# A change to a kernel

A Trainium2 kernel in raw Bass. Each change is traced through the code before it is run; then its result is given, and at the end why.

## The inputs

From the reference program:

~~~python
kernel_name = 'mk_adj_preln_d4_adj_r2_574c8e'
~~~

The reference program's inputs, by name, type and shape:

~~~text
x: float32 [4096, 128]
adj: float32 [4096, 4096]
L0_gnn_W: float32 [128, 128]
L0_gnn_a: float32 [64]
L1_gnn_W_self: float32 [128, 128]
L1_gnn_W_neigh: float32 [128, 128]
L2_gnn_W_msg: float32 [128, 128]
L2_gnn_b_msg: float32 [128]
L2_gnn_W_ih: float32 [384, 128]
L2_gnn_W_hh: float32 [384, 128]
L2_gnn_b_ih: float32 [384]
L2_gnn_b_hh: float32 [384]
L3_gnn_embed: float32 [128, 128]
L3_gnn_layer: float32 [256, 128]
L3_gnn_embed_bias: float32 [128]
L3_gnn_layer_bias: float32 [128]
~~~

## The kernel

This version passes the check below. Parts that the changes do not touch are left out, as marked.

~~~python
import concourse.bass as bass
from concourse import mybir
from contextlib import ExitStack
P = 128
N = 4096
D = 128
NT = N // P
TG = 4
NG = NT // TG
GW = TG * P
HEADS = 4
HD = D // HEADS
SPLIT = 1024.0
# ... lines 14 to 17 left out
WIDE_SPREAD = 8.0
PIECE_T = NT // 2
PIECE = PIECE_T * P
NPIECE = 2 * NT
ONE_FP8 = float(0x38)
# ... lines 23 to 28 stand in the diff
OPW = HI + LO
CHUNKS = N // GW
TURNS_START, TURNS_ROWS, TURNS_MASK, TURNS_LOGITS, TURNS_OUT, TURNS_OPERAND = 3, 11, 3, 3, 4, 7
TURNS_HEAD = 4 + TURNS_LOGITS * CHUNKS + 5 + TURNS_OUT * CHUNKS + 1
TURNS_TILE = TURNS_MASK * CHUNKS + HEADS * TURNS_HEAD
# ... lines 34 to 36 left out
UNITS = ((0, 1), (2, 3), (4, 5), (6,), (7,))
# ... lines 38 to 40 left out
M_SELF, M_NEIGH, M_MSG, M_HR, M_HZ, M_HN, M_EMB, M_TOP, M_BOT = range(9)
NM = 9
M_IH = NM
N_RAW = (NM + 3) * D
R_EMB, R_LAY = 0, D
R_COL = 2 * D
N_ROWS = R_COL + 8
W_TOP = 4096.0
def build_graph_stack(nc, x_rows, adj_pieces, proj, consts0, matrices, vectors, p1_rows, out_rows):
    fp32, fp16, u8, u32 = mybir.dt.float32, mybir.dt.float16, mybir.dt.uint8, mybir.dt.uint32
# ... lines 51 to 53 left out
    AX = mybir.AxisListType
    import math
    SCALE = 1.0 / math.sqrt(HD)
    with ExitStack() as ctx:
        def sb(name, shape, dt):
            return ctx.enter_context(nc.sbuf_tensor(name, shape, dt))
        def sem(name):
            return ctx.enter_context(nc.semaphore(name))
        adj = sb("adj", [P, NT, NT, P], u8)
        x = sb("x", [P, NT, D], fp32)
        hs_a = sb("hs_a", [P, NT, 2, D], fp16)
        region_op = sb("region_op", [P, NT * OPW], fp16)
        region_st = sb("region_st", [P, WORK], fp32)
        ident = sb("ident", [P, D], fp32)
        ident16 = sb("ident16", [P, D], fp16)
        rowbuf = sb("rowbuf", [P, TG * HI], fp32)
        hT = sb("hT", [P, GW], fp32)
        w = sb("w", [P, NT, HEADS], fp32)
        deg = sb("deg", [P, NT], fp32)
# ... lines 73 to 75 left out
        rs = sb("rs", [P, NT], fp32)
        small = sb("small", [P, 80 + D + 44], fp32)
# ... lines 78 to 93 left out
        w_ih = take_words(3 * D)
        vec = take_words(N_ROWS)
        w16 = take_words(NM * D).bitcast(fp16).rearrange("p (a m d) -> p a m d", a=2, m=NM)
        scr = take_words(240)
# ... lines 98 to 102 left out
        raw = region_st[:, raw0:raw0 + N_RAW].rearrange("p (m d) -> p m d", d=D)
        magnitude = region_st[:, raw0 + N_RAW:raw0 + N_RAW + NM * D].rearrange("p (m d) -> p m d", d=D)
# ... lines 105 to 114 left out
        junk = w[:].rearrange("p t h -> p (t h)")
        junk8 = junk.bitcast(u8)
        b3e, b3l = vec[:, R_EMB:R_EMB + D], vec[:, R_LAY:R_LAY + D]
        b_msg = vec[:, R_COL:R_COL + 1]
        b_ih, b_hh = vec[:, R_COL + 1:R_COL + 4], vec[:, R_COL + 4:R_COL + 7]
# ... lines 120 to 123 left out
        def tile(v, t):
            return v[:, t * D:(t + 1) * D]
# ... lines 126 to 133 left out
        Z_ONLY, H_ONLY, BOTH = (0, 1), (1, 2), (0, 2)
        def pair(i, part):
            return scr[:, 4 * (i + part[0]):4 * (i + part[1])]
        dve_junk = small[:, 80:208].bitcast(u8)
        STEPS_2 = 59
        y2e, y2l, brz, b_hn = scr[:, 158:159], scr[:, 159:160], scr[:, 160:162], scr[:, 162:163]
        w_scale, w_unscale = scr[:, 172:181], scr[:, 181:190]
# ... lines 141 to 153 stand in the diff
        logits = early[:, 0:N]
        outs = early[:, N:N + HD]
        hT_all = region_st[:, 0:N]
        gen = region_st[:, N:]
        gw, wa = gen[:, 0:2 * D + 2 * HEADS], gen[:, 264:272]
# ... lines 159 to 162 left out
        a16, gxn, wa_wide = hT[:, 0:GW // 2].bitcast(fp16), hT[:, GW // 2:GW // 2 + D], hT[:, GW // 2 + D:GW]
        acc = ctx.enter_context(nc.psum_tensor("acc", [P, 8, GW], fp32))
        agg = acc[:, 0:2, :]
        bank = [acc[:, i, :] for i in range(8)]
        tr16 = bank[2].bitcast(fp16).rearrange("p (a n) -> p a n", a=2)
        S = {n: sem(n) for n in (
# ... lines 169 to 175 stand in the diff
            "msg_full", "msg_ready", "gates_full", "rz_ready", "t_ready", "n_ready", "u_ready", "uT_full",
            "relu_ready", "row16hi_ready", "row16_ready", "ssh_ready", "x3_ready", "h3_tr", "h3T_ready", "emb_full", "top_full", "p1_ready", "p1_out",
            "sqa3_ready", "ssa3_ready", "na3_ready", "tha3_in", "tha3_out", "ssc3_ready", "nz3_ready", "v3_ready", "sse3_ready",
            "ne3_ready", "sse3_half", "ln3_in", "ln3_out", "th3_in", "th3_out",
# ... lines 180 to 186 stand in the diff
        def tile_of(g, t):
            return bass.ds(g * TG + t, 1)
        def group_of(g):
            return bass.ds(g * TG, TG)
        class Steps:
            def __init__(self, eng, s):
                self.eng, self.s, self.base, self.g, self.per, self.k = eng, s, 0, 0, 0, 0
            def loop(self, g, per):
                self.g, self.per, self.k = g, per, 0
            def end(self, trips):
                assert self.k == self.per, (self.k, self.per)
                self.base += trips * self.per
                self.g, self.per, self.k = 0, 0, 0
            def step(self, ins):
                ins.then_inc(self.s, 1)
                self.k += 1
                if not self.per:
                    self.base, self.k = self.base + 1, 0
            def settle(self):
                self.eng.wait_ge(self.s, self.base + self.g * self.per + self.k)
            def link(self, ins):
                self.step(ins)
# ... lines 209 to 221 stand in the diff
            general = sp.value_load(flag, min_val=0, max_val=1)
            with sp.If(general > 0):
                sp.wait_ge(S["c1_in"], 16)
                sp.wait_ge(S["c2_in"], 16)
                sp.dma_start(x[:], x_rows).then_inc(S["gen_in"], 16)
                sp.dma_start(gw, proj).then_inc(S["gen_in"], 16)
                sp.wait_ge(S["gen_in"], 32)
                sp.sem_inc(S["turn"], 1)
                sp.wait_ge(S["turn"], TURN_END)
                sp.dma_start(raw.rearrange("p m d -> p (m d)"), matrices).then_inc(S["gen_in"], 16)
                sp.dma_start(vec, vectors).then_inc(S["gen_in"], 16)
                sp.wait_ge(S["gen_in"], 64)
                sp.sem_inc(S["turn"], 1)
            sp.sem_inc(S["p1_out"], 16)
            with sp.Fori(0, NG) as g:
                sp.wait_ge(S["p1_ready"], g + 1)
                sp.dma_start(p1_rows[:, group_of(g), :], tiles(p1_sb)).then_inc(S["p1_out"], 16)
            sp.wait_ge(S["p1_out"], 16 * NG + 16)
            sp.wait_ge(S["agg_full"], 2 * NG)
            def fetch_p1(u):
                g0, n = UNITS[u][0], len(UNITS[u])
                if u >= 2:
                    sp.wait_ge(S["v3_ready"], (UNITS[u - 2][-1] + 1) * TG)
# ... lines 245 to 247 left out
            def store(t0, t1, count):
                sp.wait_ge(S["x4_ready"], count)
                sp.dma_start(out_rows[:, t0:t1, :], x[:, t0:t1, :]).then_inc(S["out_done"], 16)
# ... lines 251 to 259 left out
            sp.wait_ge(S["out_done"], 16 * (NG + 1))
        @block.vector
        def _(dve):
            v = nc.vector
            me = Steps(dve, S["dve_step"])
            def copy(dst, src):
                return v.tensor_scalar(dst, src, 1.0, None, ALU.mult)
            def anchor():
                v.memset(small[:, 50:51], 0.0)
            def statistics(g):
# ... lines 270 to 278 left out
                v.tensor_scalar(rs[:, group_of(g)].rearrange("p (t a) -> p t a", a=1), mv[:, :, 1:2], EPS_LN,
                                1.0 / SPLIT ** 2, ALU.add, ALU.mult).then_inc(S["ve_ready"], 1)
            def normalised(g, dst, steps=True):
                for t in range(TG):
                    last = v.tensor_scalar(dst(t), x[:, tile_of(g, t), :].rearrange("p a d -> p (a d)"),
                                           mean[:, tile_of(g, t)],
                                           rs[:, tile_of(g, t)], ALU.subtract, ALU.mult)
                    if steps and t < TG - 1:
                        me.step(last)
                return last
# ... lines 289 to 300 stand in the diff
                    dve.wait_ge(S["sq0_ready"], g - EARLY + 1)
                sums_b = sums.rearrange("p (t a) -> p t a", a=1).to_broadcast([P, TG, D])
                v.scalar_tensor_tensor(xn_early[:, g % EARLY, :, :], sums_b, -1.0 / D, rows, ALU.mult,
                                       ALU.add).then_inc(S["xn0_ready"], 1)
            def projected(g):
                dve.wait_ge(S["xp_full"], g + 1)
                for half in range(2):
                    b = bank[2 + g % 2 * 2 + half][:, 0:2 * (D + HEADS)].rearrange("p (t c) -> p t c", c=D + HEADS)
                    t0 = g * TG + 2 * half
                    me.step(copy(w[:, t0:t0 + 2, :], b[:, :, D:D + HEADS]))
                    last = copy(xp[:, t0:t0 + 2, :], b[:, :, 0:D])
# ... lines 312 to 320 stand in the diff
                if g == 0:
                    dve.wait_ge(S["proj_in"], 16)
                    me.step(copy(pwa[:, 0:D], pw[:, 0:D]))
                    me.step(v.tensor_tensor_reduce(out=junk, in0=pw[:, D:2 * D], in1=pw[:, D:2 * D], scale=1.0, scalar=0.0,
                                                   op0=ALU.mult, op1=ALU.add, accum_out=ext[:, 8:9]))
                    dve.wait_ge(S["wa_full"], 1)
# ... lines 327 to 348 stand in the diff
            def weighted(g):
                y = xp[:, g * TG:(g + 1) * TG, :]
                yh = y.rearrange("p t (h d) -> p (t h) d", d=HD)
                wb = w_rs[:, g * TG:(g + 1) * TG, :].rearrange("p t h -> p (t h)")
                wb = wb.rearrange("p (c a) -> p c a", a=1).to_broadcast([P, TG * HEADS, HD])
                v.tensor_tensor(yh, yh, wb, ALU.mult).then_inc(S["y_ready"], 1)
            def operand_low(g):
                dve.wait_ge(S["y_ready"], g + 1)
                dve.wait_ge(S["hi0_ready"], g + 1)
                v.tensor_tensor(op0[:, g * TG:(g + 1) * TG, HI:HI + D], xp[:, g * TG:(g + 1) * TG, :],
                                op0[:, g * TG:(g + 1) * TG, 0:D], ALU.subtract).then_inc(S["op0_ready"], 1)
            weighted(0)
            dve.wait_ge(S["whi_ready"], 1)
            v.tensor_tensor(op0[:, :, HI + D:OPW], w[:], op0[:, :, D:D + HEADS], ALU.subtract).then_inc(S["wlo_ready"], 1)
            for g in range(NG):
# ... lines 364 to 387 stand in the diff
                                        1e-12, None, ALU.max))
                me.link(v.reciprocal(rden, rden))
                num = sums[:, :, 0:D].rearrange("p t (h d) -> p t h d", d=HD)
                rb = rden.rearrange("p (t h a) -> p t h a", h=HEADS, a=1).to_broadcast([P, TG, HEADS, HD])
                v.tensor_tensor(xn.rearrange("p t (h d) -> p t h d", d=HD), num, rb, ALU.mult).then_inc(S["acc_read"], 1)
# ... lines 393 to 398 stand in the diff
            def high_operand(g, count, xnew):
                dve.wait_ge(S["rs_ready"], g + count + 1)
                normalised(g, lambda t: xnew[:, t, :]).then_inc(S["xnew_ready"], 1)
            def low_operand(g, count, xnew, hs):
                dve.wait_ge(S["hi_ready"], g + count + 1)
                dve.wait_ge(S["xnew_ready"], g + count + 1)
# ... lines 405 to 415 stand in the diff
                def row_of(v3, i):
                    return v3[:, bass.ds(i, 1), :].rearrange("p a d -> p (a d)")
                def tile_statistics(i, at, scale):
# ... lines 419 to 425 left out
                    v.tensor_scalar(grs, gmv[:, 1:2], EPS_LN, scale, ALU.add, ALU.mult).then_inc(turn, 1)
                    dve.wait_ge(turn, at + 4)
                    v.tensor_scalar(gxn, row_of(x, i), gmv[:, 0:1], grs, ALU.subtract, ALU.mult).then_inc(turn, 1)
                dve.wait_ge(turn, 2)
                copy(wa, bank[0][:, 0:2 * HEADS]).then_inc(turn, 1)
                with dve.Fori(0, NT) as i:
# ... lines 432 to 436 left out
                    copy(tile(pT, 0), bank[0][:, 0:D]).then_inc(turn, 1)
                    dve.wait_ge(turn, at + 8)
                    copy(hT_all[:, bass.ds(i * D, D)], tile(pT, 0)).then_inc(turn, 1)
                    dve.wait_ge(turn, at + 10)
                    copy(row_of(xp, i), bank[1][:, 0:D]).then_inc(turn, 1)
                with dve.Fori(0, NT) as i:
# ... lines 443 to 451 left out
                    for h in range(HEADS):
                        k = at + (CHUNKS * TURNS_MASK + h * TURNS_HEAD)
                        dve.wait_ge(turn, k)
                        copy(wa_wide, wa[:, h:h + 1].to_broadcast([P, D])).then_inc(turn, 1)
                        dve.wait_ge(turn, k + 1)
                        copy(tile(pT, 0), hT_all[:, bass.ds(i * D, D)]).then_inc(turn, 1)
                        dve.wait_ge(turn, k + 3)
                        copy(s_dst, bank[1][:, 0:1]).then_inc(turn, 1)
                        for c in range(CHUNKS):
# ... lines 461 to 463 left out
                            v.tensor_scalar(lc, bank[2], s_dst, SCALE, ALU.add, ALU.mult).then_inc(turn, 1)
# ... lines 465 to 469 left out
                        v.tensor_reduce(gmax, logits, AX.X, ALU.max).then_inc(turn, 1)
# ... lines 471 to 473 left out
                        v.reciprocal(gden, gden).then_inc(turn, 1)
                        dve.wait_ge(turn, k + 4)
                        v.memset(outs, 0.0).then_inc(turn, 1)
                        for c in range(CHUNKS):
                            kc = k + (5 + c * TURNS_OUT)
                            dve.wait_ge(turn, kc + 1)
                            copy(pT, bank[3]).then_inc(turn, 1)
# ... lines 481 to 485 left out
                with dve.Fori(0, NT) as i:
                    at = i * TURNS_OPERAND + TURN_OPERAND
                    tile_statistics(i, at, 1.0 / SPLIT ** 2)
                    hi = hs_a[:, bass.ds(i, 1), 0, :].rearrange("p a d -> p (a d)")
                    lo = hs_a[:, bass.ds(i, 1), 1, :].rearrange("p a d -> p (a d)")
                    dve.wait_ge(turn, at + 5)
                    v.tensor_scalar(hi, gxn, 0.0, None, ALU.max).then_inc(turn, 1)
# ... lines 493 to 532 stand in the diff
                v.scalar_tensor_tensor(aT16[:, 1, :], src, 1.0 / SPLIT, aT16[:, 0, :], ALU.mult,
                                       ALU.subtract).then_inc(S["aT_ready"], 1)
            with dve.Fori(0, NG) as g:
                me.loop(g, TG + 1 + 2 * TG + 1 + (TG - 1))
# ... lines 537 to 605 left out
            def layer2(a, b, c):
                A, B, E = a is not None, b is not None, c is not None
# ... lines 608 to 618 left out
                part = BOTH if B and E else H_ONLY if B else Z_ONLY
# ... lines 620 to 674 left out
            def layer3(u):
                groups = UNITS[u]
                n, g0, g1 = len(groups), groups[0], groups[-1]
                cols = TG * n
# ... lines 679 to 747 left out
                for t0 in range(0, cols, 2 if last_unit else TG):
                    t1 = t0 + (2 if last_unit else TG)
# ... lines 750 to 763 left out
        def _(pool):
            q = nc.gpsimd
            def power(dst, src, half):
                return q.tensor_tensor(dst, src, half, ALU.pow)
            def fetch(it):
# ... lines 769 to 799 stand in the diff
                for first, per in ((TURN_ROWS, TURNS_ROWS), (TURN_OPERAND, TURNS_OPERAND)):
                    with pool.Fori(0, NT) as i:
                        pool.wait_ge(S["turn"], i * per + (first + 3))
                        power(grs, grs, mhalf[:, 0:1]).then_inc(S["turn"], 1)
                pool.wait_ge(S["turn"], TURN_END + 1)
            with pool.Fori(0, NG) as g:
                inverse_deviation(g, NG)
            def norm_h(g):
                pool.wait_ge(S["ssh_ready"], g + 1)
                power(col4(NE_H), col4(SSH), phalf).then_inc(S["nrmh_ready"], 1)
            def norm_e(g, count):
                pool.wait_ge(S["sqe_ready"], g + count + 1)
                power(col4(NE_E), col4(SSE), phalf).then_inc(S["nrme_ready"], 1)
            def norm_z(g):
                pool.wait_ge(S["sqz_ready"], g + 1)
                power(col4(NE_Z), col4(SSZ), phalf).then_inc(S["nrmz_ready"], 1)
# ... lines 816 to 826 left out
            for u, groups in enumerate(UNITS):
# ... lines 828 to 830 left out
                power(c3(NA3, n), c3(SSA3, n), phalf_wide).then_inc(S["na3_ready"], 1)
                pool.wait_ge(S["ssc3_ready"], u + 1)
                power(c3(NZ3, n), c3(SSC3, n), phalf_wide).then_inc(S["nz3_ready"], 1)
                pool.wait_ge(S["sse3_ready"], u + 1)
                power(c3(NE3, n), c3(SSE3, n), phalf_wide).then_inc(S["ne3_ready"], 1)
        @block.scalar
        def _(act):
            a = nc.scalar
            def square_rows(g):
                act.wait_ge(S["xn0_ready"], g + 1)
                if g >= 2:
                    act.wait_ge(S["sq0_ready"], g - 1)
                for t in range(TG):
                    last = a.activation(tile(square_junk, g % 2 * TG + t), xn_early[:, g % EARLY, t, :], ACT.Square,
                                        accum_out=rs[:, g * TG + t:g * TG + t + 1])
# ... lines 846 to 854 left out
            act.wait_ge(S["shift_ready"], 1)
            wf = w[:].rearrange("p t h -> p (t h)")
            a.activation(wf, wf, ACT.Exp, bias=log_split, scale=SCALE).then_inc(S["w_ready"], 1)
            act.wait_ge(S["w_ready"], 1)
            a.copy(op0[:, :, D:D + HEADS], w[:]).then_inc(S["whi_ready"], 1)
            with act.Fori(0, NG) as g:
                act.wait_ge(S["y_ready"], g + 1)
                a.copy(op0[:, group_of(g), 0:D], xp[:, group_of(g), :]).then_inc(S["hi0_ready"], 1)
# ... lines 863 to 870 left out
            def high_aggregate(g, cnt, square):
# ... lines 872 to 875 left out
                a.activation(aT16[:, 0, :], src, ACT.Copy, scale=1.0 / SPLIT).then_inc(S["aThi_ready"], 1)
# ... lines 877 to 880 left out
            def logarithms(part, n):
                act.wait_ge(S["ln_in"], n)
                a.activation(pair(LNP, part), pair(CL, part), ACT.Ln, bias=1.0)
                a.activation(pair(LNM, part), pair(CL, part), ACT.Ln, bias=1.0, scale=-1.0).then_inc(S["ln_out"], 1)
# ... lines 885 to 887 left out
            act.wait_ge(S["flag_ready"], 1)
            general = act.value_load(flag, min_val=0, max_val=1)
            with act.If(general > 0):
                with act.Fori(0, NT) as i:
                    for h in range(HEADS):
                        k = CHUNKS * TURNS_MASK + h * TURNS_HEAD + 4 + CHUNKS * TURNS_LOGITS + 2
# ... lines 894 to 899 stand in the diff
                high_part(g, NG, tiles(dT), hs_b, ACT.Relu)
            def layer2(s, b, c):
                A, B, E = s is not None, b is not None, c is not None
                if A:
                    if not (isinstance(s, int) and s == 0):
# ... lines 905 to 910 left out
                if A:
                    act.wait_ge(S["msg_full"], s + 1)
                    a.activation(msgT, bank[6], ACT.Relu, bias=b_msg, scale=w_unscale[:, M_MSG:M_MSG + 1]).then_inc(S["msg_ready"], 1)
# ... lines 914 to 916 left out
                if B:
# ... lines 918 to 920 left out
                    square_sums(lambda t: tile(dT, t), col4(SSH), 1.0 / SPLIT).then_inc(S["ssh_ready"], 1)
                if A:
                    act.wait_ge(S["gates_full"], s + 1)
                    a.activation(rT, bank[4], ACT.Sigmoid, bias=brz[:, 0:1], scale=w_unsplit[:, M_HR:M_HR + 1])
                    a.activation(zT, bank[5], ACT.Sigmoid, bias=brz[:, 1:2], scale=w_unsplit[:, M_HZ:M_HZ + 1]).then_inc(S["rz_ready"], 1)
# ... lines 926 to 928 left out
                if A:
                    act.wait_ge(S["t_ready"], s + 1)
                    a.activation(rT, rT, ACT.Tanh, bias=b_ih[:, 2:3]).then_inc(S["n_ready"], 1)
                if B or E:
                    logarithms(BOTH if B and E else H_ONLY if B else Z_ONLY, b + 1 if B else NG + 1)
                if B:
                    act.wait_ge(S["emb_full"], b + 1)
                    square_sums(lambda t: tile(bank[3], t), col4(SSE), w_unsplit[:, M_EMB:M_EMB + 1]).then_inc(S["sqe_ready"], 1)
                    act.wait_ge(S["top_full"], b + 1)
                    act.wait_ge(S["p1_out"], b * 16 + 16)
                    a.activation(p1_sb, bank[4], ACT.Copy, scale=w_unsplit[:, M_TOP:M_TOP + 1]).then_inc(S["p1_ready"], 1)
# ... lines 940 to 958 left out
            def layer3(u):
                groups = UNITS[u]
# ... lines 961 to 972 left out
                for t in range(TG * n):
# ... lines 974 to 976 left out
                    last = a.activation(tile(junk8, t % TG), tile(v_rows, t), ACT.Square,
                                        accum_out=w_ih[:, 8 * SSE3 + t:8 * SSE3 + t + 1])
# ... lines 979 to 983 left out
                a.activation(c3(LNM3, n), c3(CLIP3, n), ACT.Ln, bias=1.0, scale=-1.0).then_inc(S["ln3_out"], 1)
# ... lines 985 to 989 left out
        def _(pe):
            mm = nc.tensor.matmul
            adj8 = adj[:].bitcast(fp8)
# ... lines 993 to 1005 left out
            def early_projection(g):
# ... lines 1007 to 1009 left out
                for t in range(TG):
                    half, s = t // 2, (t % 2) * (D + HEADS)
# ... lines 1012 to 1015 left out
            mm(bank[7][:, 0:HEADS], pw[:, D:2 * D], pw[:, 2 * D:2 * D + HEADS], start=True, stop=True).then_inc(S["wa_full"], 1)
            pe.wait_ge(S["c0_in"], 16)
            for g in range(NG):
                early_transposes(g)
                if g == 1:
                    pe.wait_ge(S["pwa_ready"], 1)
# ... lines 1022 to 1032 stand in the diff
                pe.wait_ge(adj_in[it], 16)
            for g in range(NG):
                pe.wait_ge(S["op0_ready"], g + 1)
                for it in range(FIRST_TILES):
                    if g == 0:
                        tile_is_in(it)
# ... lines 1039 to 1049 stand in the diff
                        last = nc.tensor.transpose(tr16[:, part, t * D:(t + 1) * D], src(part, t), ident16[:])
                return last
            def rows_times(srcT, m, dst):
                for t in range(TG):
                    for part, other in ((0, 0), (0, 1), (1, 0)):
                        last = mm(tile(dst, t), srcT[:, part, t * D:(t + 1) * D], w16[:, other, m, :],
# ... lines 1056 to 1061 left out
            def own_transposes(s):
                c = s % NG
                if s == 0:
                    pe.wait_ge(S["w16_ready"], 1)
                hs = hs_a if s < NG else hs_b
                split_transposes(lambda part, t: hs[:, c * TG + t, part, :]).then_inc(S["pre_tr"], 1)
            def own_self(s):
# ... lines 1069 to 1071 left out
                else:
                    pe.wait_ge(S["w16_ready"], 1)
                rows_times(hT16, M_SELF, bank[4]).then_inc(S["l1_self"], 1)
            def neighbours(s):
# ... lines 1076 to 1104 left out
            def new_transposes(s):
                pe.wait_ge(S["row16_ready"], s - NG + 1)
                split_transposes(lambda part, t: row16[:, part, t, :]).then_inc(S["h3_tr"], 1)
# ... lines 1108 to 1139 left out
            own = {1: {50: own_transposes, 60: own_self}, 2: {62: own_transposes}, 3: {}}
            after = {1: {8: neighbours},
                     2: {1: hidden_gates, 6: message, 11: message_gates},
                     3: {}}
# ... lines 1144 to 1150 stand in the diff
                                       18: (bottom, FOURTH + 1), 19: (bottom, FOURTH + 2)},
                          FOURTH + 4: {28: (norms, FOURTH + 3), 34: (bottom, FOURTH + 3)}}
            def aggregate(s, first, end):
                layer, c = s // NG + 1, s % NG
                hs = hs_b if layer == 2 else hs_a
                if s == THIRD and first == 0:
                    pe.wait_ge(S["t_ready"], NG)
                elif s == FOURTH and first == 0:
                    pe.wait_ge(S["x3_ready"], NG)
                elif s > FOURTH and first == 0:
                    pe.wait_ge(S["aT_ready"], s - 3)
                elif s >= 2 and first == 0:
                    pe.wait_ge(S["aT_ready"], s - 1)
                dst = (bank[BANKS_3[c % 4]] if layer == 3 else agg[:, s % 2, :]).rearrange("p (a b) -> p a b", a=TG)
                for k in range(first, end):
                    jt, part = k // 2, k % 2
                    if k in ball_steps.get(s, {}):
                        step, group = ball_steps[s][k]
# ... lines 1169 to 1197 stand in the diff
                mm(bank[0][:, 0:2 * HEADS], gw[:, D:2 * D], gw[:, 2 * D:2 * D + 2 * HEADS], start=True, stop=True).then_inc(turn, 1)
                with pe.Fori(0, NT) as i:
                    at = i * TURNS_ROWS + TURN_ROWS
                    pe.wait_ge(turn, at + 6)
                    nc.tensor.transpose(bank[0][:, 0:D], gxn, ident[:]).then_inc(turn, 1)
                    pe.wait_ge(turn, at + 9)
                    mm(bank[1][:, 0:D], tile(pT, 0), gw[:, 0:D], start=True, stop=True).then_inc(turn, 1)
                with pe.Fori(0, NT) as i:
# ... lines 1206 to 1211 left out
                    for h in range(HEADS):
# ... lines 1213 to 1216 left out
                        for c in range(CHUNKS):
                            pe.wait_ge(turn, at + (k + 4 + c * TURNS_LOGITS))
                            mm(bank[2], wa_wide, hT_all[:, c * GW:(c + 1) * GW], start=True, stop=True).then_inc(turn, 1)
                        k += 4 + CHUNKS * TURNS_LOGITS + 5
                        for c in range(CHUNKS):
                            pe.wait_ge(turn, at + (k + c * TURNS_OUT))
                            transposes(lambda t: logits[:, (c * TG + t) * P:(c * TG + t + 1) * P], bank[3]).then_inc(turn, 1)
                            pe.wait_ge(turn, at + (k + c * TURNS_OUT + 2))
                            for t in range(TG):
                                last = mm(bank[4][:, 0:HD], tile(pT, t), xp[:, c * TG + t, h * HD:(h + 1) * HD],
# ... lines 1227 to 1235 stand in the diff
            aggregate(SECOND, 0, 40)
            aggregate(THIRD, 0, 11)
            aggregate(FIRST, 36, 40)
            aggregate(THIRD, 11, 26)
            new_transposes(FIRST - 1)
# ... lines 1241 to 1289 left out
~~~

## The check

Each version is built for the chip and then run in the instruction-level simulator with its race detector on. The run must end, and the outputs must be finite and agree with the reference within bounds. A version can fail by a data race, a semaphore race, a deadlock, NaN or inf, wrong values, a read of memory that it has not written, or a refusal by the build. The simulator fills memory that was never written with NaN and refuses most reads of bytes that still belong to an earlier tile.

## Change 1, to the kernel above

~~~diff
--- before.py
+++ after.py
@@ -23,6 +23,8 @@
 WORK = 3 * PIECE
 AHEAD = 12
 EARLY = 3
+PIECES = ((0, 1), (1, 2), (2, 4), (4, 6), (6, 8))
+BATCHES = ((0, 4), (4, 7), (7, 8))
 FIRST_TILES = 4
 HI = D + HEADS + 1
 LO = D + HEADS
@@ -141,13 +143,14 @@
         w_unsplit = scr[:, 190:199]
         ih_scale = scr[:, 208:210]
         mhalf, phalf = small[:, 4:8], small[:, 8:12]
-        mhalf_wide = mhalf[:, 0:1].to_broadcast([P, NT // 2])
         top, topall = small[:, 232:241], small[:, 241:250]
+        floor = scr[:, 199:208]
         ext, extall = small[:, 211:220], small[:, 220:229]
         log_split = small[:, 28:29]
         w_rs = small[:, 80:208].rearrange("p (t h) -> p t h", h=HEADS)
         rden = small[:, 32:48]
         ones_col = small[:, 48:49]
+        ones_row = hT[0:4, 0:P]
         odd, wide = small[:, 208:209], small[:, 209:210]
         flag = small[0:1, 210:211].bitcast(mybir.dt.int32)
         st = small[:, 52:76].rearrange("p (t s) -> p t s", s=6)
@@ -169,7 +172,7 @@
             "proj_in", "c0_in", "c1_in", "c2_in",
             "consts_set", "dve_step", "act_step", "pool_step",
             "ve_ready", "rs_ready", "st_free", "wa_full", "wa_done", "xn0_ready", "tr0_full", "hT0_ready", "xp_full", "xp_read",
-            "sq0_ready", "var0_ready", "rs0_ready", "pwa_ready", "ext_ready", "extall_ready", "spread_ready", "spreadall_ready", "shift_ready", "w_ready", "whi_ready", "wlo_ready", "y_ready", "hi0_ready", "op0_ready",
+            "sq0_ready", "var0_ready", "rs0_ready", "pwa_ready", "ext_ready", "gen_step", "extT_full", "diag_ready", "extall_ready", "spread_ready", "spreadall_ready", "shift_ready", "w_ready", "whi_ready", "wlo_ready", "y_ready", "hi0_ready", "op0_ready",
             "acc_full", "acc_read", "xnew_ready", "hi_ready", "hs_ready",
             "top_ready", "topall_ready", "w16_ready", "odd_ready", "odd_sum", "flag_ready", "turn", "gen_in",
             "pre_tr", "pre_hT", "agg_full", "aThi_ready", "aT_ready", "l1_self", "l1_neigh",
@@ -180,7 +183,7 @@
             "nrmh_ready", "nrme_ready", "nrmz_ready", "sqe_ready", "sqz_ready", "ln_in", "ln_out", "th_in", "th_out", "tha_in", "tha_out",
             "z_ready", "coef_ready", "zs_ready", "bhi_ready", "norms_full", "ssa_ready", "ssc_ready", "p2_full", "v_ready",
             "x4_ready", "out_done")}
-        x_in = [sem(f"x_in{g}") for g in range(NG)]
+        x_in = [sem(f"x_in{i}") for i in range(len(PIECES))]
         p1_in3 = [sem(f"p1_in{u}") for u in range(len(UNITS))]
         adj_in = [sem(f"adj_in{it}") for it in range(NT)]
         block = ctx.enter_context(nc.Block())
@@ -209,13 +212,14 @@
                 self.settle()
         @block.sync
         def _(sp):
-            def fetch_x(g):
-                sp.dma_start(x[:, g * TG:(g + 1) * TG, :], x_rows[:, g * TG:(g + 1) * TG, :]).then_inc(x_in[g], 16)
+            def fetch_x(i):
+                t0, t1 = PIECES[i][0] * TG, PIECES[i][1] * TG
+                sp.dma_start(x[:, t0:t1, :], x_rows[:, t0:t1, :]).then_inc(x_in[i], 16)
             fetch_x(0)
+            sp.dma_start(ident[:], consts0).then_inc(S["c0_in"], 16)
             sp.dma_start(pw, proj).then_inc(S["proj_in"], 16)
-            sp.dma_start(ident[:], consts0).then_inc(S["c0_in"], 16)
-            for g in range(1, NG):
-                fetch_x(g)
+            for i in range(1, len(PIECES)):
+                fetch_x(i)
             sp.dma_start(raw.rearrange("p m d -> p (m d)"), matrices).then_inc(S["c1_in"], 16)
             sp.dma_start(vec, vectors).then_inc(S["c2_in"], 16)
             sp.wait_ge(S["flag_ready"], 1)
@@ -289,12 +293,13 @@
             v.memset(mhalf, -0.5)
             v.memset(ones_col, 1.0)
             v.memset(log_split, math.log(SPLIT))
+            v.memset(ones_row, 1.0)
             me.link(v.memset(phalf, 0.5))
             v.memset(small[:, 49:50], 0.0).then_inc(S["consts_set"], 1)
             def centred(g):
                 sums = mean[:, g * TG:(g + 1) * TG]
                 rows = x[:, g * TG:(g + 1) * TG, :]
-                dve.wait_ge(x_in[g], 16)
+                dve.wait_ge(x_in[[lo <= g < hi for lo, hi in PIECES].index(True)], 16)
                 me.link(v.tensor_reduce(sums, rows, AX.X, ALU.add))
                 if g >= EARLY:
                     dve.wait_ge(S["tr0_full"], g - EARLY + 1)
@@ -312,9 +317,9 @@
                     if half == 0:
                         me.step(last)
                 last.then_inc(S["xp_read"], 1)
-            def variances(half, groups):
-                dve.wait_ge(S["sq0_ready"], groups)
-                cols = rs[:, half * NT // 2:(half + 1) * NT // 2]
+            def variances(i):
+                dve.wait_ge(S["sq0_ready"], BATCHES[i][1])
+                cols = rs[:, BATCHES[i][0] * TG:BATCHES[i][1] * TG]
                 v.tensor_scalar(cols, cols, 1.0 / D, EPS_LN, ALU.mult, ALU.add).then_inc(S["var0_ready"], 1)
             for g in range(NG):
                 centred(g)
@@ -327,22 +332,27 @@
                     me.link(copy(pwa[:, D:D + HEADS], bank[7][:, 0:HEADS]))
                     v.memset(small[:, 50:51], 0.0).then_inc(S["pwa_ready"], 1)
                 if g == 5:
-                    variances(0, NG // 2)
+                    variances(0)
                 if g >= 2:
                     projected(g - 2)
-            variances(1, NG)
+            variances(1)
             projected(NG - 2)
+            variances(2)
             projected(NG - 1)
             dve.wait_ge(S["xp_read"], NG)
-            dve.wait_ge(S["rs0_ready"], 2)
+            dve.wait_ge(S["rs0_ready"], len(BATCHES))
             rs_b = rs[:].rearrange("p (t a) -> p t a", a=1).to_broadcast([P, NT, HEADS])
             me.link(v.tensor_tensor(w[:], w[:], rs_b, ALU.mult))
             v.tensor_reduce(ext[:, 0:4], w[:].rearrange("p t h -> p h t"), AX.X, ALU.max).then_inc(S["ext_ready"], 1)
             me.link(v.tensor_reduce(ext[:, 4:8], w[:].rearrange("p t h -> p h t"), AX.X, ALU.min))
             v.tensor_scalar(ext[:, 4:8], ext[:, 4:8], -1.0, None, ALU.mult).then_inc(S["spread_ready"], 1)
             me.step(v.memset(op0[:, :, D + HEADS:HI], 1.0))
+            dve.wait_ge(S["extT_full"], 1)
+            me.link(v.tensor_reduce(rden[0:4, 0:1], bank[7][0:4, 0:P], AX.X, ALU.max))
+            v.tensor_scalar(rden[0:4, 4:8], ident[0:4, 0:4], rden[0:4, 0:1], None, ALU.mult).then_inc(S["diag_ready"], 1)
             dve.wait_ge(S["extall_ready"], 1)
-            top_b = extall[:, 0:4].rearrange("p (a h) -> p a h", a=1).to_broadcast([P, NT, HEADS])
+            me.step(copy(extall[:, 0:4], bank[7][:, P:P + 4]))
+            top_b = bank[7][:, P:P + 4].rearrange("p (a h) -> p a h", a=1).to_broadcast([P, NT, HEADS])
             v.tensor_tensor(w[:], w[:], top_b, ALU.subtract).then_inc(S["shift_ready"], 1)
             dve.wait_ge(S["w_ready"], 1)
             me.link(v.tensor_tensor(w_rs, w[:], rs_b, ALU.mult))
@@ -364,24 +374,24 @@
                 if g + 1 < NG:
                     weighted(g + 1)
                 operand_low(g)
-            dve.wait_ge(S["spreadall_ready"], 1)
-            me.link(v.tensor_tensor(rden[:, 0:4], extall[:, 0:4], extall[:, 4:8], ALU.add))
-            me.link(v.tensor_reduce(wide, rden[:, 0:4], AX.X, ALU.max))
-            me.link(v.tensor_scalar(wide, wide, WIDE_SPREAD / SCALE, None, ALU.is_gt))
-            me.link(v.tensor_scalar(rden[:, 4:5], extall[:, 8:9], (60000.0 / SPLIT) ** 2 / D, None, ALU.is_gt))
-            me.link(v.tensor_tensor(wide, wide, rden[:, 4:5], ALU.max))
-            dve.wait_ge(S["c0_in"], 16)
-            me.step(copy(ident16[:], ident[:]))
+            def ident_and_spread():
+                dve.wait_ge(S["spreadall_ready"], 1)
+                me.link(v.tensor_tensor(rden[:, 0:4], extall[:, 0:4], extall[:, 4:8], ALU.add))
+                me.link(v.tensor_reduce(wide, rden[:, 0:4], AX.X, ALU.max))
+                me.link(v.tensor_scalar(wide, wide, WIDE_SPREAD / SCALE, None, ALU.is_gt))
+                me.link(v.tensor_scalar(rden[:, 4:5], extall[:, 8:9], (60000.0 / SPLIT) ** 2 / D, None, ALU.is_gt))
+                me.link(v.tensor_tensor(wide, wide, rden[:, 4:5], ALU.max))
+                dve.wait_ge(S["c0_in"], 16)
+                me.step(copy(ident16[:], ident[:]))
+                dve.wait_ge(S["c1_in"], 16)
+                me.link(v.tensor_scalar(magnitude.bitcast(u32), raw[:, 0:NM, :].bitcast(u32), 0x7FFFFFFF, None, ALU.bitwise_and))
+                v.tensor_reduce(top, magnitude, AX.X, ALU.max).then_inc(S["top_ready"], 1)
             def attend(g, prev):
                 last = isinstance(g, int) and g == NG - 1
                 if prev is not None:
                     low_operand(prev, 0, xn, hs_a)
-                if last:
-                    dve.wait_ge(S["c1_in"], 16)
-                    me.link(v.tensor_scalar(magnitude.bitcast(u32), raw[:, 0:NM, :].bitcast(u32), 0x7FFFFFFF, None, ALU.bitwise_and))
-                    v.tensor_reduce(top, magnitude, AX.X, ALU.max).then_inc(S["top_ready"], 1)
                 dve.wait_ge(S["acc_full"], (g + 1) * TG)
-                sums = acc[:, bass.ds(g % 2 * TG, TG), :] if not isinstance(g, int) else acc[:, g % 2 * TG:(g % 2 + 1) * TG, :]
+                sums = acc[:, TG:2 * TG, :]
                 me.step(v.tensor_scalar(deg[:, group_of(g)].rearrange("p (t a) -> p t a", a=1), sums[:, :, D + HEADS:HI],
                                         1.0, None, ALU.mult))
                 me.link(v.tensor_scalar(rden.rearrange("p (t h) -> p t h", h=HEADS), sums[:, :, D:D + HEADS],
@@ -393,6 +403,11 @@
                 dve.wait_ge(S["acc_read"], g + 1)
                 me.link(v.tensor_tensor(x[:, group_of(g), :], x[:, group_of(g), :], xn, ALU.add))
                 statistics(g)
+                if last:
+                    dve.wait_ge(S["spreadall_ready"], 1)
+                    me.link(v.tensor_reduce(odd, deg[:], AX.X, ALU.min))
+                    me.link(v.tensor_scalar(odd, odd, 0.5, None, ALU.is_lt))
+                    v.tensor_tensor(odd, odd, wide, ALU.max).then_inc(S["odd_ready"], 1)
                 high_operand(g, 0, xn)
                 if last:
                     low_operand(g, 0, xn, hs_a)
@@ -405,11 +420,37 @@
                 v.scalar_tensor_tensor(hs[:, group_of(g), 1, :], xnew, 0.0, hs[:, group_of(g), 0, :],
                                        ALU.max, ALU.subtract).then_inc(S["hs_ready"], 1)
                 dve.wait_ge(S["hs_ready"], g + count + 1)
+            def prepare_weights(me):
+                dve.wait_ge(S["c2_in"], 16)
+                dve.wait_ge(S["topall_ready"], 1)
+                me.link(v.tensor_scalar(floor, topall, 1e-30, 1.0 / W_TOP, ALU.max, ALU.mult))
+                me.link(v.reciprocal(w_scale, floor))
+                for m in range(NM):
+                    me.step(v.tensor_scalar(raw[:, m, :], raw[:, m, :], w_scale[:, m:m + 1], None, ALU.mult))
+                me.settle()
+                me.link(copy(w16[:, 0, :, :], raw[:, 0:NM, :]))
+                me.step(v.tensor_tensor(w16[:, 1, :, :], raw[:, 0:NM, :], w16[:, 0, :, :], ALU.subtract))
+                me.step(v.tensor_scalar(w_unsplit, floor, 1.0 / SPLIT, None, ALU.mult))
+                me.step(copy(w_unscale, floor))
+                me.step(v.tensor_scalar(ih_scale, w_scale[:, M_HR:M_HZ + 1], SPLIT, None, ALU.mult))
+                me.link(v.tensor_scalar(b_hn, w_scale[:, M_HN:M_HN + 1], SPLIT, None, ALU.mult))
+                me.step(v.tensor_tensor(b_hn, b_hn, b_hh[:, 2:3], ALU.mult))
+                me.step(v.tensor_tensor(brz, b_ih[:, 0:2], b_hh[:, 0:2], ALU.add))
+                for i in range(2):
+                    me.step(v.tensor_scalar(tile(w_ih, i), raw[:, M_IH + i, :], ih_scale[:, i:i + 1], None, ALU.mult))
+                me.step(copy(tile(w_ih, 2), raw[:, M_IH + 2, :]))
+                for b, y2 in ((b3e, y2e), (b3l, y2l)):
+                    me.link(v.tensor_tensor_reduce(out=dve_junk[:, 0:D], in0=b, in1=b, scale=1.0, scalar=0.0, op0=ALU.mult,
+                                                   op1=ALU.add, accum_out=y2))
+                v.memset(small[:, 51:52], 0.0).then_inc(S["w16_ready"], 1)
             attend(0, None)
-            with dve.Fori(1, NG - 1) as g:
-                me.loop(g - 1, 4 + 2 * TG + 1 + TG - 1)
+            attend(1, 0)
+            ident_and_spread()
+            prepare_weights(me)
+            with dve.Fori(2, NG - 1) as g:
+                me.loop(g - 2, 4 + 2 * TG + 1 + TG - 1)
                 attend(g, g - 1)
-            me.end(NG - 2)
+            me.end(NG - 3)
             attend(NG - 1, NG - 2)
             def general_attention():
                 turn = S["turn"]
@@ -493,40 +534,16 @@
                     dve.wait_ge(turn, at + 6)
                     v.scalar_tensor_tensor(lo, gxn, 0.0, hi, ALU.max, ALU.subtract).then_inc(turn, 1)
                 dve.wait_ge(turn, TURN_END + 1)
-            me.link(v.tensor_reduce(odd, deg[:], AX.X, ALU.min))
-            me.link(v.tensor_scalar(odd, odd, 0.5, None, ALU.is_lt))
-            v.tensor_tensor(odd, odd, wide, ALU.max).then_inc(S["odd_ready"], 1)
+                prepare_weights(Steps(dve, S["gen_step"]))
             dve.wait_ge(S["odd_sum"], 1)
-            v.tensor_scalar(flag, bank[4][0:1, 0:1], 0.5, None, ALU.is_gt).then_inc(S["flag_ready"], 1)
+            v.tensor_scalar(flag, bank[3][0:1, 0:1], 0.5, None, ALU.is_gt).then_inc(S["flag_ready"], 1)
+            me.link(v.tensor_scalar(deg[:], deg[:], 1.0, None, ALU.max))
+            me.link(v.reciprocal(deg[:], deg[:]))
             dve.wait_ge(S["flag_ready"], 1)
             general = dve.value_load(flag, min_val=0, max_val=1)
             with dve.If(general > 0):
                 general_attention()
-            dve.wait_ge(S["c2_in"], 16)
-            me.step(v.tensor_scalar(deg[:], deg[:], 1.0, None, ALU.max))
-            dve.wait_ge(S["topall_ready"], 1)
-            me.link(v.tensor_scalar(topall, topall, 1e-30, 1.0 / W_TOP, ALU.max, ALU.mult))
-            me.link(v.reciprocal(w_scale, topall))
-            for m in range(NM):
-                me.step(v.tensor_scalar(raw[:, m, :], raw[:, m, :], w_scale[:, m:m + 1], None, ALU.mult))
-            me.settle()
-            me.link(copy(w16[:, 0, :, :], raw[:, 0:NM, :]))
-            me.step(v.tensor_tensor(w16[:, 1, :, :], raw[:, 0:NM, :], w16[:, 0, :, :], ALU.subtract))
-            me.step(v.tensor_scalar(w_unsplit, topall, 1.0 / SPLIT, None, ALU.mult))
-            me.step(copy(w_unscale, topall))
-            me.step(v.tensor_scalar(ih_scale, w_scale[:, M_HR:M_HZ + 1], SPLIT, None, ALU.mult))
-            me.step(v.tensor_scalar(b_hn, w_scale[:, M_HN:M_HN + 1], SPLIT, None, ALU.mult))
-            me.link(v.reciprocal(deg[:], deg[:]))
             me.step(v.tensor_scalar(deg[:], deg[:], w_unscale[:, M_NEIGH:M_NEIGH + 1], None, ALU.mult))
-            me.step(v.tensor_tensor(b_hn, b_hn, b_hh[:, 2:3], ALU.mult))
-            me.step(v.tensor_tensor(brz, b_ih[:, 0:2], b_hh[:, 0:2], ALU.add))
-            for i in range(2):
-                me.step(v.tensor_scalar(tile(w_ih, i), raw[:, M_IH + i, :], ih_scale[:, i:i + 1], None, ALU.mult))
-            me.step(copy(tile(w_ih, 2), raw[:, M_IH + 2, :]))
-            for b, y2 in ((b3e, y2e), (b3l, y2l)):
-                me.link(v.tensor_tensor_reduce(out=junk, in0=b, in1=b, scale=1.0, scalar=0.0, op0=ALU.mult,
-                                               op1=ALU.add, accum_out=y2))
-            v.memset(small[:, 51:52], 0.0).then_inc(S["w16_ready"], 1)
             def low_aggregate(g, count):
                 dve.wait_ge(S["aThi_ready"], g + count + 1)
                 src = agg[:, bass.ds((g + count) % 2, 1), :].rearrange("p a n -> p (a n)") if count < 2 * NG else bank[BANKS_3[g % 4]]
@@ -769,31 +786,28 @@
                 src = adj_pieces[2 * it:2 * it + 2].rearrange("a p n -> p a n")
                 dst = adj[:].bitcast(fp8)[:, it, :, :].rearrange("p (a j) n -> p a (j n)", a=2)
                 pool.dma_start(dst, src).then_inc(adj_in[it], 16)
+            pool.wait_ge(x_in[2], 16)
             for it in range(AHEAD):
                 fetch(it)
             pool.wait_ge(S["consts_set"], 1)
             def inverse_deviation(g, count):
                 pool.wait_ge(S["ve_ready"], g + count + 1)
                 power(rs[:, group_of(g)], rs[:, group_of(g)], mhalf).then_inc(S["rs_ready"], 1)
-            def first_deviations(half):
-                cols = rs[:, half * NT // 2:(half + 1) * NT // 2]
-                pool.wait_ge(S["var0_ready"], half + 1)
-                power(cols, cols, mhalf_wide).then_inc(S["rs0_ready"], 1)
-            first_deviations(0)
-            for it in range(AHEAD, AHEAD + 4):
-                fetch(it)
-            first_deviations(1)
-            pool.wait_ge(S["ext_ready"], 1)
-            q.partition_all_reduce(extall[:, 0:4], ext[:, 0:4], P, bass.bass_isa.ReduceOp.max).then_inc(S["extall_ready"], 1)
-            for it in range(AHEAD + 4, NT):
+            def first_deviations(i):
+                cols = rs[:, BATCHES[i][0] * TG:BATCHES[i][1] * TG]
+                pool.wait_ge(S["var0_ready"], i + 1)
+                half = mhalf[:, 0:1].to_broadcast([P, (BATCHES[i][1] - BATCHES[i][0]) * TG])
+                power(cols, cols, half).then_inc(S["rs0_ready"], 1)
+            for i in range(len(BATCHES)):
+                first_deviations(i)
+            for it in range(AHEAD, NT):
                 fetch(it)
             pool.wait_ge(S["spread_ready"], 1)
             q.partition_all_reduce(extall[:, 4:9], ext[:, 4:9], P, bass.bass_isa.ReduceOp.max).then_inc(S["spreadall_ready"], 1)
-            with pool.Fori(0, NG - 1) as g:
-                inverse_deviation(g, 0)
             pool.wait_ge(S["top_ready"], 1)
             q.partition_all_reduce(topall, top, P, bass.bass_isa.ReduceOp.max).then_inc(S["topall_ready"], 1)
-            inverse_deviation(NG - 1, 0)
+            with pool.Fori(0, NG) as g:
+                inverse_deviation(g, 0)
             pool.wait_ge(S["flag_ready"], 1)
             general = pool.value_load(flag, min_val=0, max_val=1)
             with pool.If(general > 0):
@@ -894,6 +908,7 @@
                         act.wait_ge(S["turn"], i * TURNS_TILE + (TURN_ATTEND + k))
                         a.activation(logits, logits, ACT.Exp, bias=gmax, accum_out=gden).then_inc(S["turn"], 1)
                 act.wait_ge(S["turn"], TURN_END + 1)
+                act.wait_ge(S["w16_ready"], 2)
             with act.Fori(0, NG) as g:
                 own_rows_T(g, 0)
                 high_aggregate(g, 0, False)
@@ -1022,11 +1037,15 @@
                 if g:
                     early_projection(g - 1)
             early_projection(NG - 1)
+            pe.wait_ge(S["ext_ready"], 1)
+            nc.tensor.transpose(bank[7][0:4, 0:P], ext[:, 0:4], ident[:]).then_inc(S["extT_full"], 1)
+            pe.wait_ge(S["diag_ready"], 1)
+            mm(bank[7][:, P:P + 4], ones_row, rden[0:4, 4:8], start=True, stop=True).then_inc(S["extall_ready"], 1)
             pe.wait_ge(S["wlo_ready"], 1)
             def attend(it, jts):
                 for jt in jts:
-                    mm(bank[it % (2 * TG)][:, 0:HI], adj8[:, it, jt, :], op0[:, jt, 0:HI], start=(jt == 0), stop=False)
-                    last = mm(bank[it % (2 * TG)][:, 0:LO], adj8[:, it, jt, :], op0[:, jt, HI:OPW], start=False,
+                    mm(bank[TG + it % TG][:, 0:HI], adj8[:, it, jt, :], op0[:, jt, 0:HI], start=(jt == 0), stop=False)
+                    last = mm(bank[TG + it % TG][:, 0:LO], adj8[:, it, jt, :], op0[:, jt, HI:OPW], start=False,
                               stop=(jt == NT - 1))
                 return last
             def tile_is_in(it):
@@ -1039,11 +1058,6 @@
                     last = attend(it, range(g * TG, (g + 1) * TG))
                     if g == NG - 1:
                         last.then_inc(S["acc_full"], 1)
-            for it in range(FIRST_TILES, NT):
-                tile_is_in(it)
-                if it % TG == 0 and it >= 2 * TG:
-                    pe.wait_ge(S["acc_read"], it // TG - 1)
-                attend(it, range(NT)).then_inc(S["acc_full"], 1)
             def split_transposes(src):
                 for part in range(2):
                     for t in range(TG):
@@ -1144,7 +1158,9 @@
             late = {15: new_transposes, 26: embed, 32: own_part}
             back = {44: update_back}
             FIRST, SECOND, THIRD, FOURTH = range(2 * NG, 2 * NG + 4)
-            both_zero = {10: own_transposes, 16: own_self, 24: neighbours}
+            AHEAD_1 = 44
+            both_zero = {45: own_transposes, 50: own_self, 57: neighbours}
+            both_one = {20: own_transposes, 30: own_self, 34: neighbours}
             ball_steps = {FOURTH: {36: (norms, FIRST), 37: (norms, SECOND), 40: (bottom, FIRST), 41: (bottom, SECOND)},
                           FOURTH + 1: {48: (norms, THIRD), 49: (norms, FOURTH), 52: (bottom, THIRD), 53: (bottom, FOURTH)},
                           FOURTH + 3: {12: (norms, FOURTH + 1), 13: (norms, FOURTH + 2),
@@ -1169,29 +1185,38 @@
                         step(group)
                     if s == 1 and k in both_zero:
                         both_zero[k](0)
-                    if k and s not in (0, 1) and s <= FIRST and k in after[(s - 1) // NG + 1]:
+                    if s == 2 and k in both_one:
+                        both_one[k](1)
+                    if k and s not in (0, 1, 2) and s <= FIRST and k in after[(s - 1) // NG + 1]:
                         after[(s - 1) // NG + 1][k](s - 1)
                     if k in late and NG <= s - 2 < 2 * NG - 1:
                         late[k](s - 2)
                     if k in back and NG <= s - 1 < 2 * NG - 1:
                         back[k](s - 1)
-                    if s and k in own[layer]:
+                    if s > 1 and k in own[layer]:
                         own[layer][k](s)
-                    if (c == 0 or s in (SECOND, THIRD, FOURTH)) and jt % TG == 0 and part == 0:
+                    if (c == 0 or s in (1, SECOND, THIRD, FOURTH)) and jt % TG == 0 and part == 0:
                         pe.wait_ge(S["hs_ready"], (layer - 1) * NG + jt // TG + 1)
                     last = mm(dst, hs[:, jt, part, :], adj8[:, c * TG:(c + 1) * TG, jt, :],
                               start=(k == 0), stop=(k == 2 * NT - 1))
                 if end == 2 * NT:
                     last.then_inc(S["agg_full"], 1)
-            pe.wait_ge(S["acc_read"], NG - 1)
-            aggregate(0, 0, 36)
-            pe.wait_ge(S["acc_read"], NG)
+            for it in range(FIRST_TILES, NT):
+                if it % TG == 0:
+                    if it >= 2 * TG:
+                        aggregate(0, 2 * it - 4 * TG, 2 * it - 2 * TG)
+                    pe.wait_ge(S["acc_read"], it // TG)
+                tile_is_in(it)
+                attend(it, range(NT)).then_inc(S["acc_full"], 1)
+            aggregate(0, 48, 56)
+            aggregate(1, 0, 24)
             pe.wait_ge(S["odd_ready"], 1)
-            mm(bank[4][0:1, 0:1], odd, ones_col, start=True, stop=True).then_inc(S["odd_sum"], 1)
-            aggregate(0, 36, 56)
+            mm(bank[3][0:1, 0:1], odd, ones_col, start=True, stop=True).then_inc(S["odd_sum"], 1)
+            aggregate(1, 24, AHEAD_1)
             pe.wait_ge(S["flag_ready"], 1)
             general = pe.value_load(flag, min_val=0, max_val=1)
             with pe.If(general > 0):
+                mm(bank[1].rearrange("p (a b) -> p a b", a=TG), hs_a[:, 0, 0, :], adj8[:, 0:TG, 0, :], start=False, stop=True)
                 mm(bank[0].rearrange("p (a b) -> p a b", a=TG), hs_a[:, 0, 0, :], adj8[:, 0:TG, 0, :], start=False, stop=True)
                 turn = S["turn"]
                 pe.wait_ge(turn, 1)
@@ -1227,9 +1252,12 @@
                                           start=(t == 0), stop=(t == TG - 1))
                             last.then_inc(turn, 1)
                 pe.wait_ge(turn, TURN_END + 1)
+                pe.wait_ge(S["w16_ready"], 2)
                 aggregate(0, 0, 56)
+                aggregate(1, 0, AHEAD_1)
             aggregate(0, 56, 2 * NT)
-            for s in range(1, 2 * NG):
+            aggregate(1, AHEAD_1, 2 * NT)
+            for s in range(2, 2 * NG):
                 aggregate(s, 0, 2 * NT)
             aggregate(FIRST, 0, 36)
             update_back(FIRST - 1)
~~~

### Trace

1. Hunks in order.
- Constants: `PIECES` and `BATCHES` split the eight groups as 1,1,2,2,2 and 4,3,1.
- Views: `floor = scr[:, 199:208]`, `ones_row = hT[0:4, 0:P]`; `mhalf_wide` goes.
- Semaphores: `gen_step`, `extT_full`, `diag_ready` added; `x_in` has five entries.
- Sync: x in five pieces, `c0_in` ahead of `proj_in`.
- Vector, early: three `variances`, a cross-partition maximum through bank 7.
- Vector, attention: accumulators always in banks 4 to 7; `ident_and_spread` now also computes `top`; `prepare_weights` moves between `attend(1, 0)` and the loop; `odd` moves into the last `attend`.
- Vector, after: flag from bank 3, second `prepare_weights` in the general branch.
- Pool: wait on `x_in[2]`, three deviations, both reductions before one loop of `inverse_deviation`.
- Scalar and tensor: `w16_ready` 2 in the general branch; aggregate 0 interleaved with attention, aggregate 1 after it, split around the odd matmul and the flag.

2. Pieces: `index(True)` gives g=0→0, 1→1, 2,3→2, 4,5→3, 6,7→4. Tiles 0:4, 4:8, 8:16, 16:24, 24:32 cover all 32, and each wait targets the piece holding its group. Pool's `x_in[2]` wait depends on a sync DMA alone, so it is met.

3. Batches: columns 0:16, 16:28, 28:32, with waits `sq0_ready` 4, 7, 8. `var0_ready` reaches 1, 2, 3 and Pool waits for `i + 1`. Each `half` broadcast has 16, 12 or 4 columns, matching `cols`. Vector then waits `rs0_ready` 3. Could `variances(0)` at g=5 block? It needs squares of groups 0..3, whose centred rows were issued before it, so nothing on Vector stands in the way.

4. Cross-partition maximum: transpose of `ext[:, 0:4]` (128×4) gives `bank[7][0:4, 0:128]`, fp32. Vector reduces it to `rden[0:4, 0:1]`, scales the 4×4 identity, and the matmul with K=4, `ones_row` 4×128 and `rden[0:4, 4:8]` gives 128×4, each column one head's maximum. `extT_full` and `diag_ready` order both directions, and `extall_ready` guards the readback. `ident` is read by the tensor engine after its `c0_in` wait; Vector's read comes after `extT_full`, which follows that wait. `ones_row` is written before `consts_set`; whether the unseen early copies use `hT` cannot be read from the printed lines.

5. Does `attend` with `bank[TG + it % TG]` overwrite unread sums? For it=4 the tensor engine waits `acc_read` 1, for it=8 `acc_read` 2, for it=28 `acc_read` 7. Each is the group that last used banks 4 to 7. The last reader of bank 7 columns P:P+4 is the subtraction before `shift_ready`; `w_ready`, the weights and `op0_ready` follow it, so the first attention matmul is behind it.

6. Now the vector and Pool sequences around the first group, run by hand.
Vector after the early phase: `attend(0, None)`. It waits `acc_full` 4, which the first-tiles loop supplies (it=0..3 at g=7). It reads the sums, waits `acc_read` 1, adds into x, and `statistics(0)` increments `ve_ready` to 1. `last` is false for g=0. Then `high_operand(g, 0, xn)` runs `dve.wait_ge(S["rs_ready"], g + count + 1)`, that is `rs_ready` ≥ 1.

7. Who increments `rs_ready`? Only `power(...).then_inc(S["rs_ready"], 1)` in Pool's `inverse_deviation`; `rs0_ready` is another semaphore. Pool's order after `consts_set` is now: three `first_deviations`, the fetches, `wait_ge(S["spread_ready"], 1)` and its reduction, then `pool.wait_ge(S["top_ready"], 1)`, the `topall` reduction, and only then `with pool.Fori(0, NG) as g: inverse_deviation(g, 0)`. The removed lines had `pool.Fori(0, NG - 1)` before the `top_ready` wait.

8. Who increments `top_ready`? The only printed increment is `v.tensor_reduce(top, magnitude, ...).then_inc(S["top_ready"], 1)`, now the last line of `ident_and_spread`. Could that function run earlier? The calls are `attend(0, None)`, `attend(1, 0)`, `ident_and_spread()`. The definition itself issues nothing, and the increment formerly inside `attend` is removed.

9. Values at the stop: `ve_ready` = 1, `rs_ready` = 0, `top_ready` = 0. Vector holds at `rs_ready` ≥ 1 inside `attend(0, None)`; Pool holds at `top_ready` ≥ 1. Vector executes its stream in order, so it cannot reach `ident_and_spread`, and Pool cannot reach its loop. The cycle does not depend on timing or data.

10. Do other engines break it? The tensor engine finishes it=4..7 after `acc_read` 1, then `aggregate(0, 0, 8)` waits `hs_ready` 1, which needs the blocked `high_operand`. Scalar and sync await later products. None of their printed lines touches `rs_ready` or `top_ready`.

11. Remaining places, briefly. `prepare_weights` keeps `topall` intact by writing `floor`, so the second call in the general branch starts from the same maxima; it counts on its own `gen_step` from 0. `w16_ready` 2 guards Scalar and the tensor engine there. The odd matmul goes to bank 3, outside 4 to 7. Aggregate 0 ranges are 0:8, 8:16, up to 40:48, then 48:56 and 56:64, contiguous; aggregate 1 is 0:24, 24:44, 44:64. Steps 45, 50, 57 fall in the final range, after the flag. Loop counting `me.end(NG - 3)` matches `Fori(2, NG - 1)`, five trips. Whether `w16`'s unseen storage is idle during attention is not decided by the printed lines, but execution never gets there.

12. Weighing: the circular wait in steps 6 to 9 is certain on every schedule and is met at the first group of attention, ahead of anything uncertain such as the placement of `ones_row` or `w16`. The forecast is that Vector and Pool will wait on each other for ever.

Verdict before the run: it deadlocks (chance of passing: 3 in 100).

### Result

The version deadlocked.

~~~text
DeadlockException: Deadlock detected!
simulate(): machine quiescent with 26 timeline(s) still parked — deadlock:
  core 0 I-2801: parked on SemWait { wait: SyncWait { sync_type: semaphore, id: 141, ant_name: Some("top_ready"), wait_mode: sem_ge_imm, wait_value: Some(1), wait_reg: None }, receive_overhead_ns: 35 }
  core 0 I-318: parked on SemWait { wait: SyncWait { sync_type: semaphore, id: 109, ant_name: Some("rs_ready"), wait_mode: sem_ge_imm, wait_value: Some(1), wait_reg: None }, receive_overhead_ns: 7 }
  core 0 I-4089: parked on SemWait { wait: SyncWait { sync_type: semaphore, id: 140, ant_name: Some("hs_ready"), wait_mode: sem_ge_imm, wait_value: Some(1), wait_reg: None }, receive_overhead_ns: 29 }
[cut]
~~~

## Trying a fix

Steps 6 to 9 found this: Pool's wait for `top_ready` 1 is I-2801, Vector's for `rs_ready` 1 is I-318. I-4089, `hs_ready` 1, is step 10's follower; the message is cut. Pool must serve groups 0 and 1 before `top_ready`.

~~~diff
--- before.py
+++ after.py
@@ -805,7 +805,9 @@
             pool.wait_ge(S["spread_ready"], 1)
             q.partition_all_reduce(extall[:, 4:9], ext[:, 4:9], P, bass.bass_isa.ReduceOp.max).then_inc(S["spreadall_ready"], 1)
+            for g in range(2):
+                inverse_deviation(g, 0)
             pool.wait_ge(S["top_ready"], 1)
             q.partition_all_reduce(topall, top, P, bass.bass_isa.ReduceOp.max).then_inc(S["topall_ready"], 1)
-            with pool.Fori(0, NG) as g:
+            with pool.Fori(2, NG) as g:
                 inverse_deviation(g, 0)
             pool.wait_ge(S["flag_ready"], 1)
~~~

Pool now gives `rs_ready` 1 and 2, so both attends before `ident_and_spread` finish and `top_ready` follows. `prepare_weights` gets `topall_ready`, and groups 2 to 7 bring the count to 8. The tensor engine's aggregates ask only for `hs_ready` counts reachable without later sums. The remaining risk is a fault the deadlock hid: early writes of `w16`, `floor` or `magnitude` over storage in left-out lines. That risk is moderate. Chance of passing: 83 in 100.

The patched version passed the check.

The run confirms that the patch cures the deadlock; it does not test the added loop and the changed loop bound apart, and the patched version was not run on a chip. The patch splits the single `inverse_deviation` loop around the `topall` reduction, as Vector's order asks: `top_ready` comes after its wait for `rs_ready` 2. The cause's "Pool must serve groups 0 and 1 before `top_ready`" is too strong. Issuing the `magnitude` and `top` lines before `attend(0, None)` would break the cycle too, though whether the storage of `magnitude` is free that early rests on left-out lines.

## Why change 1 failed

The deciding rule comes from the code's wait graph: an increment placed behind a wait that needs it never runs. The Trainium skill's page on debugging hangs lists an unsatisfiable set of semaphore waits as a cause of hangs, so a chip would hang too (not run).

In the starting kernel Pool ran `pool.Fori(0, NG - 1)` before its `top_ready` wait, and Vector raised `top_ready` in the last `attend` before its own `high_operand`.

The trace in hindsight. Steps 6 to 9 decided it, and they hold. Step 10's prediction that the tensor engine stops at `hs_ready` 1 in `aggregate(0, 0, 8)` agrees with the third parked wait. Step 12 is wrong in one clause: the stop is not ahead of the `ones_row` question, because `ones_row` is written before `consts_set` and read by the matmul that raises `extall_ready`, both before `attend(0, None)`.

The `ones_row` doubt of step 4 and the `w16` doubt of step 11 rested on left-out lines. The failing run does not settle them. The patched version leaves both as they are and passes, which clears them in the simulator only.

To carry over. When a one-time reduction is moved ahead of a loop of per-group replies on one engine, find where the other engine issues the increment it waits for, and check that no wait on replies that now come after the reduction stands before it.
